# A change to a kernel

A Trainium2 kernel in raw Bass. Each change is traced through the code before it is run; then its result is given, and at the end why.

## The inputs

From the reference program:

~~~python
kernel_name = 'mk_gnn_preln_d1_gnn_r16_673c24'
~~~

The reference program's inputs, by name, type and shape:

~~~text
x: float32 [1024, 512]
src: int32 [16384]
dst: int32 [16384]
L0_gnn_cond: float32 [16, 256, 512]
L0_gnn_bn_w: float32 [512]
L0_gnn_bn_b: float32 [512]
L0_gnn_gcn_in_w: float32 [512, 512]
L0_gnn_gcn_in_b: float32 [512]
L0_gnn_gcn_out_w: float32 [512, 512]
L0_gnn_gcn_out_b: float32 [512]
L0_gnn_Wq: float32 [4, 512, 512]
L0_gnn_Wk: float32 [4, 512, 512]
L0_gnn_Wv: float32 [4, 512, 512]
L0_gnn_Wo: float32 [4, 512, 512]
L0_gnn_ln2_w: float32 [4, 512]
L0_gnn_ln2_b: float32 [4, 512]
L0_gnn_ln3_w: float32 [4, 512]
L0_gnn_ln3_b: float32 [4, 512]
L0_gnn_geglu_w: float32 [4, 512, 4096]
L0_gnn_geglu_b: float32 [4, 4096]
L0_gnn_ffo_w: float32 [4, 2048, 512]
L0_gnn_ffo_b: float32 [4, 512]
~~~

## The kernel

This version passes the check below. Parts that the changes do not touch are left out, as marked.

~~~python
import concourse.bass as bass
from concourse import mybir
from contextlib import ExitStack
def gnn_preln_kernel(
    nc: bass.Bass,
    x: bass.AP,
    src: bass.AP,
    dst: bass.AP,
    condT: bass.AP,
    pieces: bass.AP,
    cols: bass.AP,
    rows: bass.AP,
    out: bass.AP,
):
# ... lines 15 to 21 left out
    P = 128
    N, D = x.shape
    NT, KC = N // P, D // P
    GROUPS = condT.shape[0]
    M = condT.shape[3] // 2
    PAIRS = 4
    E = src.shape[0] * src.shape[1]
    CHUNKS = E // P
    HALF = N // 2
# ... lines 31 to 34 left out
    FIRST_PIECES = 10
    COL = {"bn_w": 0, "bn_b": 4, "ln2_w": 8, "ln2_b": 24, "ln3_w": 40, "ln3_b": 56, "geglu_b": 72}
    EPS = 1e-5
    FLUSHES = 3
    FLUSH = (CHUNKS + NT - 1) // FLUSHES
    SLOTS = CHUNKS + NT
    RING = 8
    DIGIT, MID_LOW, MID_HIGH = 5776.0, 2880.0, 2880.0
    SHIFT, MINUS = 545.0, -238.5
# ... lines 44 to 51 stand in the diff
        def sem(name):
            return ctx.enter_context(nc.semaphore(name))
        stage = sb("stage", [P, 2, 1024], f32)
        oT_hi = sb("oT_hi", [P, PAIRS, P], f32r)
        oT_lo = sb("oT_lo", [P, PAIRS, P], f32r)
        o_full = sb("o_full", [P, PAIRS, P], f32)
        full = sb("full", [P, 2, D], f32)
        bias_row = sb("bias_row", [P, D], f32)
        cols_sb = sb("cols_sb", [P, cols.shape[1]], f32)
        ident = sb("ident", [P, P], f32)
# ... lines 62 to 73 left out
        x_mv = sb("x_mv", [P, NT, 2], f32)
        x_veps = sb("x_veps", [P, NT], f32)
        x_rstd = sb("x_rstd", [P, NT], f32)
        index = sb("index", [P, 1], f32)
# ... lines 78 to 93 left out
        (h,), (oh_s, oh_d, iota0, iota1, shift, minus, before, ones16, ind, ge, per_col, need_row) = overlay(
            [("h", [P, NT, D], f32)],
            [("oh_s", [P, RING, P], f16), ("oh_d", [P, RING, HALF], f16), ("iota0", [P, SLOTS], f16),
             ("iota1", [P, HALF], f16), ("shift", [P, HALF], f16), ("minus", [P, P], f16),
             ("before", [P, P], f16), ("ones16", [P, P], f16), ("ind", [P, NT, P], f16),
             ("ge", [P, SLOTS], f16), ("per_col", [P, NT], f16), ("need_row", [P, P], f16)])
# ... lines 100 to 102 left out
        (w_lo,), (_, dig_l, xs_b) = overlay(
            [("w_lo", [P, 4, KC, D], f32r)],
            [("over_wq_lo", [P, KC, D], f32), ("dig_l", [P, NT, HALF], f32), ("xs_b", [P, NT // 2, D], f32)])
        (at_hi,), cond, xT3 = overlay(
            [("at_hi", [P, NT, N], f32r)],
            [(f"cond{s}_{part}", [P, KC, 2 * M], f32r) for s in range(2) for part in ("hi", "lo")],
            [(f"xT3{s}_{part}", [P, KC, HALF], f32r) for s in range(2) for part in ("hi", "lo")])
        cond_hi, cond_lo, xT3_hi, xT3_lo = cond[0::2], cond[1::2], xT3[0::2], xT3[1::2]
        (at_lo,), (counts,), (z1, x1), (v_hi, v_lo), (wg_hi, wg_lo) = overlay(
            [("at_lo", [P, NT, N], f32r)],
            [("counts", [P, NT, N], f32)],
            [("z1", [P, NT, D], f32), ("x1", [P, NT, D], f32)],
            [("v_hi", [P, 2, 4, D], f32r), ("v_lo", [P, 2, 4, D], f32r)],
            [("wg_hi", [P, 2, KC, 2, 256], f32r), ("wg_lo", [P, 2, KC, 2, 256], f32r)])
        (x0T,), (xs_2,), (kT_hi, kT_lo, pT), (wf_hi, wf_lo) = overlay(
            [("x0T", [P, KC, N], f32)],
            [("xs_2", [P, NT, D], f32)],
            [("kT_hi", [P, 2 * M], f32r), ("kT_lo", [P, 2 * M], f32r),
             ("pT", [P, 4, 2, P], f32r)],
            [("wf_hi", [P, 2, 2, D], f32r), ("wf_lo", [P, 2, 2, D], f32r)])
        (d_low, d_high), (xs_hi,), (pe_, pn, q_sb, z2, xT2_hi, xT2_lo), (f0_hi, f0_lo) = overlay(
            [("d_low", [P, CHUNKS, 32], f16), ("d_high", [P, CHUNKS, 32], f16)],
            [("xs_hi", [P, NT, D], f32r)],
            [("p_exp", [P, 2, M], f32), ("p_norm", [P, 2, M], f32), ("q_sb", [P, D], f32),
             ("z2", [P, D], f32), ("xT2_hi", [P, KC, P], f32r), ("xT2_lo", [P, KC, P], f32r)],
            [("f0_hi", [P, 2, N], f32r), ("f0_lo", [P, 2, N], f32r)])
        (c_in,), (xs_lo,), (z3,), (f1_hi, f1_lo) = overlay(
            [("c_in", [P, 2, KC * 2 * M], f32)],
            [("xs_lo", [P, NT, D], f32r)],
            [("z3", [P, NT, D], f32)],
            [("f1_hi", [P, 2, N], f32r), ("f1_lo", [P, 2, N], f32r)])
        (ends_i, low_i, pay, d5, pos, chunk, lane, srt, bank_i), (qbd_hi, qbd_lo), (gel, ff) = overlay(
            [("ends_i", [P, 2, CHUNKS], i32), ("low_i", [P, CHUNKS], i32), ("pay", [P, 2, CHUNKS], f32),
             ("d5", [P, 2, CHUNKS], f16), ("pos", [P, CHUNKS], f32), ("chunk", [P, CHUNKS], f32),
             ("lane", [P, CHUNKS], f32), ("srt", [P, 4, SLOTS], f32), ("bank_i", [P, SLOTS], i32)],
            [("qbd_hi", [P, PAIRS, 2, P], f32r), ("qbd_lo", [P, PAIRS, 2, P], f32r)],
            [("gel", [P, 2, D], f32), ("ff", [P, 2, D], f32)])
        yT_hi = w_hi[:, 1:3].rearrange("p a c n -> p (a c n)").rearrange("p (k n) -> p k n", n=N)
# ... lines 141 to 146 stand in the diff
        def xs_of(use, t):
            return xs_2[:, t, :] if use else (xs_a, xs_b)[t // (NT // 2)][:, t % (NT // 2), :]
        ps = ctx.enter_context(nc.psum_tensor("ps", [P, 8, 512], f32))
        sums = ps[:, :, :].rearrange("p a n -> p (a n)")
        K_BANK, V_BANK, S_BANK, T_BANK, PV_BANK, X_BANK, Y_BANK = 0, 1, 2, 3, 4, 6, 7
        cond_s = [nc.dram_tensor(f"cond_{part}_s", [GROUPS, P, KC * 2 * M], f32, kind="Internal").ap()
                  for part in ("hi", "lo")]
        at_s = [nc.dram_tensor(f"at_{part}_s", [P, NT * N], f32, kind="Internal").ap()
                for part in ("hi", "lo")]
        res_s = nc.dram_tensor("res_s", [N, D], f32, kind="Internal").ap()
# ... lines 157 to 160 left out
        cond_out = [sem("cond_out0"), sem("cond_out1")]
        cond_in = [sem("cond_in0"), sem("cond_in1")]
        res_out = [sem("res_out0"), sem("res_out1")]
        res_in = [sem("res_in0"), sem("res_in1")]
        at_out, at_in, out_done = sem("at_out"), sem("at_in"), sem("out_done")
        waited = sem("waited")
        const_ok, iota_ok, before_ok = sem("const_ok"), sem("iota_ok"), sem("before_ok")
# ... lines 168 to 173 stand in the diff
        ln = sem("ln")
        rs = sem("rs")
        x_ln, x_rs, x1_ok = sem("x_ln"), sem("x_rs"), sem("x1_ok")
        x0_ok, res_ok, x0_mm, x0T_ok = sem("x0_ok"), sem("res_ok"), sem("x0_mm"), sem("x0T_ok")
        bn_ok, bnf_ok, y_hi, y_lo = sem("bn_ok"), sem("bnf_ok"), sem("y_hi"), sem("y_lo")
        c_hi, c_lo = sem("c_hi"), sem("c_lo")
# ... lines 180 to 186 stand in the diff
            sem("g_mm"), sem("xs_ok"), sem("xs_hi_ok"), sem("xs_lo_ok"), sem("agg_mm"), sem("gcn_ok"))
        hT_mm = sem("hT_mm")
        w_hi_ok, w_ok = sem("w_hi_ok"), sem("w_ok")
        k_mm, k_hi_ok, k_ok = sem("k_mm"), sem("k_hi_ok"), sem("k_ok")
# ... lines 191 to 209 left out
        def bits(ap):
            return ap.bitcast(f32)
# ... lines 212 to 214 left out
        def attn_place(part, which, half):
            return (w_hi, w_lo)[part][:, which, 2 * half:2 * half + 2, :].rearrange("p k n -> p (k n)")
# ... lines 217 to 225 left out
        def _(sp):
            sp.dma_start(ends_i[:, 0, :], src).then_inc(ends_in, 16)
            sp.dma_start(ends_i[:, 1, :], dst).then_inc(ends_in, 16)
            for half in range(2):
                r = slice(half * NT // 2, (half + 1) * NT // 2)
                sp.dma_start(x1[:, r, :], x.rearrange("(t p) d -> p t d", p=P)[:, r, :]).then_inc(x_in[half], 16)
            sp.dma_start(cols_sb[:, :], cols).then_inc(cols_in, 16)
            sp.dma_start(bias_row[:, :], rows[0:1, :].partition_broadcast(P)).then_inc(row_in, 16)
            def piece(n, slot, first=False):
                if not first:
                    sp.wait_ge(w_ok, n - 1)
                sp.dma_start(stage[:, slot, :], pieces[n]).then_inc(stage_in[slot], 16)
            piece(0, 0, True)
            piece(1, 1, True)
            sp.dma_start(c_in[:, 0, :], condT[0].rearrange("p k n -> p (k n)")).then_inc(c_in_in[0], 16)
            for g in range(GROUPS):
                s = g % 2
                if g + 1 < GROUPS:
                    if g:
                        sp.wait_ge(c_lo, g)
                    sp.dma_start(c_in[:, 1 - s, :], condT[g + 1].rearrange("p k n -> p (k n)"))\
                      .then_inc(c_in_in[1 - s], 16)
                sp.wait_ge(c_lo, g + 1)
                for part, buf in zip(cond_s, (cond_hi, cond_lo)):
                    sp.dma_start(part[g], bits(buf[s][:, :, :].rearrange("p k n -> p (k n)"))).then_inc(cond_out[s], 16)
                if g in (1, 2):
                    r = slice((g - 1) * NT // 2, g * NT // 2)
                    sp.wait_ge(x1_ok, g * NT // 2)
                    sp.dma_start(res_s.rearrange("(t p) d -> p t d", p=P)[:, r, :], x1[:, r, :])\
# ... lines 255 to 265 stand in the diff
                    sp.dma_start(bits(buf[slot][:, :, :].rearrange("p k n -> p (k n)")), part[g])\
                      .then_inc(cond_in[slot], 16)
            sp.wait_ge(at_out, 32)
            sp.wait_ge(agg_half, 1)
            load_cond(0, 0)
            sp.wait_ge(agg_mm, NT)
# ... lines 272 to 274 left out
            with sp.Fori(0, L) as l:
# ... lines 276 to 279 left out
                with sp.Fori(0, MG // 2) as j:
                    for a in range(2):
                        for r in range(4):
                            n = FIRST_PIECES + PIECES * l + 8 * j + 4 * a + r
                            sp.wait_ge(w_ok, n - 1)
                            sp.dma_start(stage[:, r % 2, :], pieces[n]).then_inc(stage_in[r % 2], 16)
# ... lines 286 to 292 left out
            for part, buf in zip(at_s, (at_hi, at_lo)):
                sp.dma_start(bits(buf[:, :, :].rearrange("p t n -> p (t n)")), part).then_inc(at_in, 16)
            sp.wait_ge(w_ok, FIRST_PIECES + PIECES * L)
            for half, buf in enumerate((w_hi, w_lo)):
                r = slice(half * NT // 2, (half + 1) * NT // 2)
                sp.dma_start(bits(buf[:, 3]), res_s.rearrange("(t p) d -> p t d", p=P)[:, r, :])\
# ... lines 299 to 303 left out
            for s in range(2):
                sp.wait_ge(res_out[s], 16)
                sp.wait_ge(cond_out[s], 32 * GROUPS // 2)
        @block.gpsimd
        def _(pool):
            pool.sem_inc(f_ok, 2)
            pool.sem_inc(x3_ok, 2)
            pool.memset(ident[:, :], 0.0).then_inc(const_ok, 1)
            pool.memset(mhalf[:, :], -0.5).then_inc(const_ok, 1)
            pool.wait_ge(const_ok, 2)
            pool.affine_select(out=ident[:, :], in_=ident[:, :], compare_op=ALU.not_equal, fill=1.0, base=0,
                               pattern=[[-1, P]], channel_multiplier=1).then_inc(const_ok, 1)
# ... lines 316 to 322 stand in the diff
            pool.memset(shift[:, :], SHIFT).then_inc(const_ok, 1)
            pool.memset(minus[:, :], MINUS).then_inc(const_ok, 1)
            def rsqrt(k):
                wait_apart(pool, ln, 2 * k + 2)
                pool.tensor_scalar(veps[:, :], mv[:, 1:2], EPS, None, ALU.add).then_inc(rs, 1)
                pool.wait_ge(rs, 2 * k + 1)
                pool.tensor_tensor(rstd[:, :], veps[:, :], mhalf[:, 0:1], ALU.pow).then_inc(rs, 1)
            def w_low(n, slot, hi, lo):
                pool.wait_ge(w_hi_ok, n + 1)
                pool.tensor_tensor(lo, stage[:, slot, :], bits(hi), ALU.subtract).then_inc(w_ok, 1)
            for half in range(2):
                r = slice(half * NT // 2, (half + 1) * NT // 2)
                pool.wait_ge(x_ln, NT * half + NT)
# ... lines 336 to 349 stand in the diff
                                   ALU.subtract).then_inc(d_apart_ok, 1)
            pool.wait_ge(d5_ok, 1)
# ... lines 352 to 372 stand in the diff
            def xs_split(use, step):
                for t in range(0, NT, step):
                    pool.wait_ge(xs_hi_ok, NT * use + t + 1)
# ... lines 376 to 398 stand in the diff
                def x2_low(g):
                    pool.wait_ge(x2_hi_ok, GROUPS * l + g + 1)
                    pool.tensor_tensor(xT2_lo[:, :, :].rearrange("p k n -> p (k n)"), full[:, 0, :],
                                       bits(xT2_hi[:, :, :].rearrange("p k n -> p (k n)")),
                                       ALU.subtract).then_inc(x2_ok, 1)
# ... lines 404 to 411 left out
                def x3_low(t):
                    r = slice(t % 4 * P, (t % 4 + 1) * P)
                    pool.wait_ge(x3_hi_ok, NT * l + t + 1)
                    pool.tensor_tensor(xT3_lo[t // 4][:, :, r],
                                       full[:, t % 2, :].rearrange("p (k n) -> p k n", n=P),
                                       bits(xT3_hi[t // 4][:, :, r]), ALU.subtract).then_inc(x3_ok, 1)
                def f_low(j, a, s):
                    half, c = s // 2, s % 2
                    pool.wait_ge(f_hi_ok, 32 * l + 8 * j + 4 * a + s + 1)
                    pool.tensor_tensor(f_lo[a][:, c, half * HALF:(half + 1) * HALF], ff[:, s % 2, :],
                                       bits(f_hi[a][:, c, half * HALF:(half + 1) * HALF]),
                                       ALU.subtract).then_inc(f_ok, 1)
                def weights_low(j, a, s):
                    w_low(FIRST_PIECES + PIECES * l + 8 * j + 4 * a + 2 + s, s % 2,
# ... lines 426 to 456 left out
            for t in range(NT):
                pool.wait_ge(y_hi, KC + t + 1)
                pool.tensor_tensor(yT_lo[:, :, t * P:(t + 1) * P],
                                   full[:, t % 2, :].rearrange("p (k n) -> p k n", n=P),
                                   bits(yT_hi[:, :, t * P:(t + 1) * P]), ALU.subtract).then_inc(y_lo, 1)
            xs_split(1, 2)
        @block.scalar
        def _(act):
            def w_high(n, slot, place):
                wait_apart(act, stage_in[slot], 8 * n + (16 if slot == 0 else 8))
                act.activation(place, stage[:, slot, :], ACT.Copy).then_inc(w_hi_ok, 1)
# ... lines 468 to 472 left out
            def cond_high(g):
                s = g % 2
                if g >= 2:
                    act.wait_ge(cond_out[s], 32 * (g // 2))
                act.wait_ge(c_in_in[s], 16 * (g // 2 + 1))
                act.activation(cond_hi[s][:, :, :].rearrange("p k n -> p (k n)"), c_in[:, s, :], ACT.Copy)\
                    .then_inc(c_hi, 1)
            cond_high(0)
            cond_high(1)
            for n in range(2):
                w_high(n, n, attn_place(0, 0, n))
# ... lines 484 to 488 left out
            for k in range(KC):
                act.wait_ge(bn_ok, 3)
                if k:
                    act.wait_ge(y_lo, k)
                act.activation(full[:, :, :].rearrange("p a n -> p (a n)"), x0T[:, k, :], ACT.Identity,
                               scale=bn[:, k:k + 1], bias=bn[:, KC + k:KC + k + 1]).then_inc(bnf_ok, 1)
                act.wait_ge(bnf_ok, k + 1)
                act.activation(yT_hi[:, k, :], full[:, :, :].rearrange("p a n -> p (a n)"), ACT.Copy)\
                    .then_inc(y_hi, 1)
# ... lines 498 to 509 stand in the diff
                    act.wait_ge(a_round, NT * f + t + 1)
                    act.activation(place[t], place[t], ACT.Copy, bias=-ROUND).then_inc(a_digit, 1)
# ... lines 512 to 538 stand in the diff
                    act.wait_ge(v_mm, u + 1)
                    act.activation(v_hi[:, slot, mc, :], ps[:, bank, :], ACT.Copy).then_inc(v_hi_ok, 1)
                def k_high(u):
                    act.wait_ge(k_mm, u + 1)
                    act.activation(kT_hi[:, :], ps[:, K_BANK, :], ACT.Copy).then_inc(k_hi_ok, 1)
                def x2_high(g):
                    act.wait_ge(full2_ok, g + 1)
                    act.activation(xT2_hi[:, :, :].rearrange("p k n -> p (k n)"), full[:, 0, :], ACT.Copy)\
# ... lines 547 to 550 left out
                def q_high(g):
                    act.wait_ge(qt_mm, g + 1)
                    for e in range(2):
                        r = slice(64 * e, 64 * e + 64)
# ... lines 555 to 561 left out
                def x3_high(t):
                    act.wait_ge(t3_mm, NT * l + t + 1)
                    wait_apart(act, x3_ok, NT * l + t + 1)
                    for k in range(KC):
                        last = act.activation(full[:, t % 2, k * P:(k + 1) * P],
# ... lines 567 to 664 left out
            act.wait_ge(w_ok, FIRST_PIECES + PIECES * L)
            for t in range(NT):
                act.wait_ge(bnf_ok, KC + t + 1)
                act.activation(yT_hi[:, :, t * P:(t + 1) * P],
                               full[:, t % 2, :].rearrange("p (k n) -> p k n", n=P), ACT.Copy)\
                    .then_inc(y_hi, 1)
# ... lines 671 to 673 left out
        def _(dve):
            dve.sem_inc(o_part_ok, 2)
            dve.sem_inc(h_att, 1)
            def norm_stats(k, parts):
                for n, part in enumerate(parts):
                    st = dve.bn_stats(stats[:, n, :], part)
# ... lines 680 to 695 left out
            for b in range(NT):
                last = dve.tensor_scalar(ind[:, b, :], blk_i, float(b), None, ALU.is_equal)
            last.then_inc(ind_ok, 1)
            dve.wait_ge(ends_ok, 4)
# ... lines 700 to 707 stand in the diff
                for t in tiles:
                    dve.bn_stats(x_stats[:, t, :], x1[:, t, :]).then_inc(x_ln, 1)
                dve.wait_ge(x_ln, NT * half + NT // 2)
                for t in tiles:
# ... lines 712 to 719 stand in the diff
            dve.wait_ge(col_ok, 1)
            dve.wait_ge(before_ok, 1)
            dve.tensor_tensor(upto, before[:, :].unsqueeze(1).broadcast_to([P, NT, P]),
                              per_col[:, :].unsqueeze(2).broadcast_to([P, NT, P]), ALU.mult).then_inc(upto_ok, 1)
            dve.wait_ge(n_mm, 1)
            dve.tensor_scalar(need[0:NT, :], ps[0:NT, 1, 0:1], (P - 1) / 2, 1.0 / P, ALU.add, ALU.mult)\
# ... lines 726 to 729 left out
            dve.tensor_scalar(need[0:NT, :], need[0:NT, :], ROUND, None, ALU.add).then_inc(need_ok, 1)
# ... lines 731 to 734 left out
            dve.tensor_scalar(need_row[0:NT, :], need[0:NT, 0:1].broadcast_to([NT, P]), ROUND, None, ALU.subtract)\
# ... lines 736 to 739 left out
            dve.tensor_scalar(start_c[:, :], ps[:, 1, NT:2 * NT], float(P), None, ALU.mult).then_inc(start_ok, 1)
# ... lines 741 to 745 left out
            for b in range(NT):
                last = dve.scalar_tensor_tensor(pos_in[:, b, :], ps[:, 2 + b // 4, b % 4 * P:(b % 4 + 1) * P],
                                                start_c[:, b:b + 1], ind[:, b, :], ALU.add, ALU.mult)
            last.then_inc(pos_ok, 1)
            dve.wait_ge(pos_ok, 1)
            dve.tensor_reduce(pos[:, :], pos_in.rearrange("p b c -> p c b"), AX.X, ALU.add).then_inc(pos_ok, 1)
            dve.wait_ge(pos_ok, 2)
            dve.tensor_scalar(chunk[:, :], pos[:, :], 1.0 / P, -(P - 1) / 2 / P, ALU.mult, ALU.add).then_inc(pos_ok, 1)
            dve.wait_ge(pos_ok, 3)
            dve.tensor_scalar(chunk[:, :], chunk[:, :], ROUND, None, ALU.add).then_inc(pos_ok, 1)
            dve.wait_ge(pos_ok, 4)
            dve.tensor_scalar(chunk[:, :], chunk[:, :], ROUND, None, ALU.subtract).then_inc(pos_ok, 1)
            dve.wait_ge(pos_ok, 5)
# ... lines 759 to 764 stand in the diff
                    .then_inc(x1_ok, 1)
            def batch_stats():
                dve.wait_ge(x0T_ok, NT)
                for k in range(KC):
                    for half in range(2):
                        last = dve.bn_stats(x_stats[:, 2 * k + half, :], x0T[:, k, half * HALF:(half + 1) * HALF])
                    last.then_inc(b_ln, 1)
                dve.wait_ge(b_ln, KC)
                for k in range(KC):
                    dve.bn_aggr(x_mv[:, k, :], x_stats[:, 2 * k:2 * k + 2, :].rearrange("p a s -> p (a s)"))\
                        .then_inc(b_ln, 1)
            def batch_scale():
# ... lines 777 to 779 left out
                dve.tensor_tensor(sc, x_rstd[:, 0:KC], cols_sb[:, COL["bn_w"]:COL["bn_w"] + KC], ALU.mult)\
                    .then_inc(bn_ok, 1)
                dve.wait_ge(bn_ok, 1)
                dve.tensor_tensor(sh, x_mv[:, 0:KC, 0], sc, ALU.mult).then_inc(bn_ok, 1)
                dve.wait_ge(bn_ok, 2)
                dve.tensor_tensor(sh, cols_sb[:, COL["bn_b"]:COL["bn_b"] + KC], sh, ALU.subtract).then_inc(bn_ok, 1)
            def scatter(c):
                if c >= RING:
                    dve.wait_ge(oh_used, c - RING + 1)
                dve.tensor_scalar(oh_s[:, c % RING, :], iota0[:, 0:P], lane[:, c:c + 1], None, ALU.is_equal)
                for a in range(2):
# ... lines 791 to 799 stand in the diff
                    dve.tensor_scalar(ge[0:NT, :], iota0[0:NT, :], first_c[0:NT, 0:1], None, ALU.is_ge)\
                        .then_inc(ge_ok, 1)
                if c == 19:
                    batch_scale()
                if c in range(20, 20 + 4 * NT, 4):
                    x_sum((c - 20) // 4)
                if c == 55:
                    dve.wait_ge(ge_mm, 1)
                    dve.tensor_scalar(bank_i[0:1, :], ps[0:1, 3, 0:SLOTS], float(HALF), -float(HALF),
                                      ALU.mult, ALU.add).then_inc(bank_ok, 1)
                if c == 92:
                    dve.wait_ge(deg_mm, 1)
                    for q in range(4):
                        last = dve.tensor_scalar(deg[32 * q:32 * q + 32, :], ps[0:32, 2, q:32:4], 1.0, None, ALU.add)
                    last.then_inc(deg_ok, 1)
            to, of, w, upper = (srt[:, n, :] for n in range(4))
            dve.wait_ge(oh_used, CHUNKS)
            dve.tensor_scalar(upper, ps[:, 0, 0:SLOTS], HALF + 1.0, None, ALU.is_ge).then_inc(srt_ok, 1)
# ... lines 818 to 820 left out
            dve.scalar_tensor_tensor(to, upper, -float(HALF), ps[:, 0, 0:SLOTS], ALU.mult, ALU.add).then_inc(srt_ok, 1)
            dve.scalar_tensor_tensor(w, upper, DIGIT - 1.0, w, ALU.mult, ALU.add).then_inc(srt_ok, 1)
            dve.wait_ge(srt_ok, 5)
            def one_hots(j):
                n = CHUNKS + j
                dve.wait_ge(oh_used, n - RING + 1)
                dve.tensor_scalar(oh_s[:, n % RING, :], iota0[:, 0:P], of[:, j:j + 1], w[:, j:j + 1],
                                  ALU.is_equal, ALU.mult)
                dve.tensor_scalar(oh_d[:, n % RING, :], iota1[:, :], to[:, j:j + 1], None, ALU.is_equal)\
                    .then_inc(oh_ok, 1)
            def take_low(f, t):
                dve.wait_ge(a_digit, NT * f + t + 1)
                if f == 0:
# ... lines 834 to 848 stand in the diff
                    if j // FLUSH == 1:
                        for half in range(2):
# ... lines 851 to 862 stand in the diff
                    a_low_odd(t - 1)
            a_low_odd(NT - 1)
            def gcn(use):
                if use:
                    for half in range(2):
                        for t in range(half * NT // 2, (half + 1) * NT // 2):
                            dve.wait_ge(g_mm, NT * use + t + 1)
                            dve.tensor_scalar(xs_of(use, t), ps[:, t, :], dinv[:, t:t + 1], None, ALU.mult)\
                                .then_inc(xs_ok, 1)
                        for t in range(half * NT // 2 + 1, (half + 1) * NT // 2, 2):
                            dve.wait_ge(xs_hi_ok, NT * use + t + 1)
                            dve.tensor_tensor(xs_lo[:, t, :], xs_of(use, t), bits(xs_hi[:, t, :]), ALU.subtract)\
                                .then_inc(xs_lo_odd, 1)
                dve.wait_ge(row_in, 16 if use == 0 else 16 * (L + 2))
                for t in range(NT):
                    dve.wait_ge(agg_mm, NT * use + t + 1)
                    dve.scalar_tensor_tensor(h[:, t, :], ps[:, t, :], dinv[:, t:t + 1], bias_row[:, :],
                                             ALU.mult, ALU.add).then_inc(gcn_ok, 1)
                    if use:
# ... lines 882 to 884 left out
                        dve.tensor_tensor(h[:, t, :], h[:, t, :], bits((w_hi, w_lo)[half][:, 3, t % (NT // 2), :]),
                                          ALU.add).then_inc(res_ok, 1)
            gcn(0)
            dve.wait_ge(gcn_ok, NT)
            with dve.Fori(0, L) as l:
                norm0 = 2 * NT * l
                def v_low(u, mc, slot, bank=V_BANK):
                    dve.wait_ge(v_hi_ok, u + 1)
                    dve.tensor_tensor(v_lo[:, slot, mc, :], ps[:, bank, :], bits(v_hi[:, slot, mc, :]),
                                      ALU.subtract).then_inc(v_ok, 1)
# ... lines 895 to 967 left out
                def residual(g, k):
                    dve.wait_ge(wo_mm, GROUPS * l + g + 1)
                    dve.tensor_tensor(h[:, g, :], h[:, g, :], ps[:, Y_BANK, :], ALU.add).then_inc(h_att, 1)
                    wait_apart(dve, h_att, GROUPS * l + g + 2)
                    norm_stats(k, [h[:, g, :]])
                def z3_of(g, k):
                    norm_wait(k)
                    dve.tensor_scalar(z3[:, g, :], h[:, g, :], mv[:, 0:1], rstd[:, 0:1],
                                      ALU.subtract, ALU.mult).then_inc(z3_ok, 1)
                    dve.wait_ge(z3_ok, GROUPS * l + g + 1)
                    dve.tensor_tensor(h[:, g, :], h[:, g, :], bias_row[:, :], ALU.add).then_inc(h_bias, 1)
                def z2_of(g, k):
                    norm_wait(norm0 + k)
                    dve.tensor_scalar(z2[:, :], h[:, g, :], mv[:, 0:1], rstd[:, 0:1],
                                      ALU.subtract, ALU.mult).then_inc(z2_ok, 1)
# ... lines 983 to 1010 left out
                def mlp_step(j, a, s):
# ... lines 1012 to 1015 left out
                    dve.scalar_tensor_tensor(
                        ff[:, s % 2, :], ps[:, step_bank(j, a, s, 0), :],
                        cols_sb[:, bass.ds(COL["geglu_b"] + 32 * l + 4 * j + 2 * a + c, 1)],
                        gel[:, s % 2, :], ALU.add, ALU.mult).then_inc(ff_ok, 1)
# ... lines 1020 to 1042 left out
            for t in range(NT):
                dve.wait_ge(hT_mm, t + 1)
                if t >= 2:
                    dve.wait_ge(y_lo, KC + t - 1)
                dve.tensor_copy(full[:, t % 2, :], ps[:, t, :]).then_inc(bnf_ok, 1)
            gcn(1)
        @block.tensor
        def _(pe):
            def product(bank, steps, first=True, last=True):
                n = len(steps)
                for i, (l_hi, l_lo, r_hi, r_lo) in enumerate(steps):
                    pe.matmul(bank, l_hi, r_hi, start=(first and i == 0), stop=False)
                    pe.matmul(bank, l_hi, r_lo, start=False, stop=False)
                    end = pe.matmul(bank, l_lo, r_hi, start=False, stop=(last and i == n - 1))
                return end
# ... lines 1058 to 1062 left out
            def x_transpose(t):
                pe.wait_ge(x0_ok, t + 1)
# ... lines 1065 to 1071 left out
            pe.wait_ge(before_ok, 1)
            pe.wait_ge(upto_ok, 1)
            for half in range(2):
                part = slice(4 * half, 4 * half + 4)
# ... lines 1076 to 1088 left out
            def g_product(t, bank):
                r = slice(t * P, (t + 1) * P)
                product(ps[:, bank, :], [(yT_hi[:, k, r], yT_lo[:, k, r], w_hi[:, 0, k, :], w_lo[:, 0, k, :])
                                         for k in range(KC)]).then_inc(g_mm, 1)
            for c in range(CHUNKS):
                pe.wait_ge(oh_ok, c + 1)
                pe.matmul(ps[:, 0, 0:2 * SLOTS], oh_s[:, c % RING, :], oh_d[:, c % RING, 0:2 * SLOTS],
                          start=(c == 0), stop=(c == CHUNKS - 1)).then_inc(oh_used, 1)
# ... lines 1097 to 1100 left out
                if c in range(48, 80):
                    if c == 48:
                        pe.wait_ge(d_oh_ok, 2)
                    for e in range(4 * (c - 48), 4 * (c - 48) + 4):
                        last = pe.matmul(ps[0:32, 2, 0:32], d_low[:, e, :], d_high[:, e, :], start=(e == 0),
                                         stop=(e == CHUNKS - 1))
                    if c == 79:
                        last.then_inc(deg_mm, 1)
                if c in range(96, 96 + 4 * NT, 4):
                    t = (c - 96) // 4
                    if t == 0:
                        pe.wait_ge(y_lo, KC)
                        pe.wait_ge(w_ok, 2)
                        pe.wait_ge(x0T_ok, NT)
                    if t >= 4:
                        pe.wait_ge(xs_ok, t - 3)
                    g_product(t, 4 + t % 4)
            def open_sums(f):
# ... lines 1119 to 1126 stand in the diff
            pe.wait_ge(const_ok, 6)
            for j in range(FLUSH * FLUSHES):
                if j % FLUSH == 0:
                    open_sums(j // FLUSH)
                if j % RING == 0:
                    _, at = nc.values_load_multi_w_load_instructions(
                        bank_i[0:1, j:j + RING], engines=[mybir.EngineType.PE], min_val=0, max_val=N // P * HALF - HALF,
                        skip_runtime_bounds_check_because="a count of blocks, 1 to 8, times 512 less 512")
                n = CHUNKS + j
                pe.wait_ge(oh_ok, n + 1)
# ... lines 1137 to 1164 stand in the diff
                def k_product(u, p, slot):
                    r = slice(p * P, (p + 1) * P)
                    product(ps[:, K_BANK, :], [(w_hi[:, 1, k, r], w_lo[:, 1, k, r],
                                                cond_hi[slot][:, k, :], cond_lo[slot][:, k, :])
                                               for k in range(KC)]).then_inc(k_mm, 1)
                def v_product(u, mc, slot, bank=V_BANK):
                    if u is not None:
                        pe.wait_ge(v_ok, u)
                    r = slice(mc * P, (mc + 1) * P)
                    product(ps[:, bank, :], [(cond_hi[slot][:, k, r], cond_lo[slot][:, k, r],
                                                w_hi[:, 2, k, :], w_lo[:, 2, k, :])
                                               for k in range(KC)]).then_inc(v_mm, 1)
                def s_product(u, g, p):
# ... lines 1178 to 1180 left out
                    for b in range(2):
                        r = slice(b * M, (b + 1) * M)
                        last = product(ps[:, S_BANK, r], [(qbd_hi[:, p, b, :], qbd_lo[:, p, b, :],
# ... lines 1184 to 1246 left out
                def unit(u, g, p, par, last=False, first=False, opens_last=False, group0=False):
# ... lines 1248 to 1264 left out
                    if p == 2 and last:
                        t3(3)
                        pe.wait_ge(w_ok, FIRST_PIECES + PIECES * l + 2)
# ... lines 1268 to 1284 left out
                    if p == 3 and last:
                        t3(5)
                        mlp_product(0, 0, 0, 1, slice(2 * P, HALF)).then_inc(u_mm, 1)
# ... lines 1288 to 1297 left out
                pe.wait_ge(w_ok, PIECES * l + FIRST_PIECES)
# ... lines 1299 to 1317 left out
                def mlp_up(j, a):
                    pe.wait_ge(w_ok, FIRST_PIECES + PIECES * l + 8 * j + 4 * a + 1)
                    for s in range(4):
                        mlp_step(j, a, s)
                def mlp_down(j, a, first=False):
                    pe.wait_ge(w_ok, FIRST_PIECES + PIECES * l + 8 * j + 4 * a + 3)
# ... lines 1324 to 1343 left out
                mlp_product(0, 0, 2, 1, slice(2 * P, HALF)).then_inc(u_mm, 1)
# ... lines 1345 to 1358 left out
            pe.wait_ge(w_ok, FIRST_PIECES + PIECES * L)
            for t in range(NT):
                pe.wait_ge(y_lo, KC + t + 1)
# ... lines 1362 to 1364 left out
def _arrays(inputs):
    import numpy as np
    a = {n.replace("L0_gnn_", ""): np.asarray(v) for n, v in inputs.items()}
    D = a["x"].shape[1]
    P, L = 128, a["Wq"].shape[0]
# ... lines 1370 to 1401 left out
~~~

## The check

Each version is built for the chip and then run in the instruction-level simulator with its race detector on. The run must end, and the outputs must be finite and agree with the reference within bounds. A version can fail by a data race, a semaphore race, a deadlock, NaN or inf, wrong values, a read of memory that it has not written, or a refusal by the build. The simulator fills memory that was never written with NaN and refuses most reads of bytes that still belong to an earlier tile. The race detector takes semaphore waits and drains, with what follows from them, as order. Queue order serves between TensorE's matmuls and transposes, except in the row-tile case below; on another engine it does not order a compute instruction's write after an earlier compute instruction's read, whatever the distance. It also counts as data races, when nothing orders them, two engines on one PSUM bank and 32-partition quadrant, reads included; two matmuls from different row tiles of one tiling mode into one bank and quadrant; and two Pool instructions in which different Q7 cores both read or both write the same 16 partitions, the cores being counted from each operand's start partition. A wait on an engine's compute instruction covers its earlier compute instructions. Most reads of SBUF or PSUM bytes last written under another tensor's name are refused, padding included.

## Change 1, to the kernel above

~~~diff
--- before.py
+++ after.py
@@ -44,8 +44,8 @@
     ROUND = 1.5 * 2.0 ** 23
     Q_SCALE = 0.125
     assert NT == GROUPS and L * 32 == 128 and FLUSH * FLUSHES == CHUNKS + NT - 1 and CHUNKS == P
-    assert P * SHIFT * MINUS == -(MID_LOW + DIGIT * MID_HIGH) and FLUSH * P <= 2 * MID_LOW
-    assert FLUSH * P * DIGIT - DIGIT * MID_HIGH - MID_LOW < 2.0 ** 24 and MID_LOW + DIGIT * MID_HIGH < 2.0 ** 24
+    assert P * SHIFT * MINUS == -(MID_LOW + DIGIT * MID_HIGH) and FLUSH * P + 1 <= 2 * MID_LOW + 1
+    assert (FLUSH * P + 1) * DIGIT - DIGIT * MID_HIGH - MID_LOW < 2.0 ** 24 and MID_LOW + DIGIT * MID_HIGH < 2.0 ** 24
     with ExitStack() as ctx:
         def sb(name, shape, dt, where=ctx):
             return where.enter_context(nc.sbuf_tensor(name, shape, dt))
@@ -141,6 +141,8 @@
         yT_lo = w_lo[:, 1:3].rearrange("p a c n -> p (a c n)").rearrange("p (k n) -> p k n", n=N)
         f_hi, f_lo = [f0_hi, f1_hi], [f0_lo, f1_lo]
         pos_in = dig_h[:, 0:2, :].rearrange("p a (c n) -> p (a c) n", n=P)
+        strip = ind[:, :, :].rearrange("p b n -> p (b n)")[:, 0:HALF + 3 * P]
+        one_of = [ind[:, 3, :], ind[:, 7, :]]
         upto = dig_l[:, 0, :].bitcast(f16).rearrange("p (b n) -> p b n", n=P)
         d5_i = dig_l[:, 1, 0:2 * CHUNKS].bitcast(i32).rearrange("p (a n) -> p a n", a=2)
         blk_i = dig_l[:, 2, 0:CHUNKS].bitcast(i32)
@@ -168,6 +170,7 @@
         ends_ok, ind_ok, d5_ok, pay_ok = sem("ends_ok"), sem("ind_ok"), sem("d5_ok"), sem("pay_ok")
         col_mm, col_ok, upto_ok, n_mm, need_ok = (sem("col_mm"), sem("col_ok"), sem("upto_ok"), sem("n_mm"),
                                                   sem("need_ok"))
+        strip_ok, a_acc = sem("strip_ok"), sem("a_acc")
         start_mm, start_ok, rank_mm, pos_ok = sem("start_mm"), sem("start_ok"), sem("rank_mm"), sem("pos_ok")
         ge_ok, ge_mm, bank_ok, srt_ok = sem("ge_ok"), sem("ge_mm"), sem("bank_ok"), sem("srt_ok")
         d_apart_ok, d_sq_ok, d_oh_ok, b_ln, b_rs = sem("d_apart_ok"), sem("d_sq_ok"), sem("d_oh_ok"), sem("b_ln"), sem("b_rs")
@@ -180,7 +183,6 @@
         oh_ok, oh_used, a_hi, a_lo = sem("oh_ok"), sem("oh_used"), sem("a_hi"), sem("a_lo")
         a_round, a_digit, a_low, a_add, a_dec = (sem("a_round"), sem("a_digit"), sem("a_low"), sem("a_add"),
                                                  sem("a_dec"))
-        a_self = sem("a_self")
         a_lo_odd, xs_lo_odd, agg_half = sem("a_lo_odd"), sem("xs_lo_odd"), sem("agg_half")
         deg_mm, deg_ok, dinv_ok = sem("deg_mm"), sem("deg_ok"), sem("dinv_ok")
         g_mm, xs_ok, xs_hi_ok, xs_lo_ok, agg_mm, gcn_ok = (
@@ -255,11 +257,16 @@
                       .then_inc(res_out[g - 1], 16)
             for n in range(2, 4):
                 piece(n, n % 2)
+            for n in range(4, 6):
+                piece(n, n % 2)
+            sp.wait_ge(a_hi, NT)
+            sp.dma_start(at_s[0], bits(at_hi[:, :, :].rearrange("p t n -> p (t n)"))).then_inc(at_out, 16)
+            for n in range(6, 8):
+                piece(n, n % 2)
             sp.wait_ge(a_lo, NT // 2)
             sp.wait_ge(a_lo_odd, NT // 2)
-            for part, buf in zip(at_s, (at_hi, at_lo)):
-                sp.dma_start(part, bits(buf[:, :, :].rearrange("p t n -> p (t n)"))).then_inc(at_out, 16)
-            for n in range(4, FIRST_PIECES):
+            sp.dma_start(at_s[1], bits(at_lo[:, :, :].rearrange("p t n -> p (t n)"))).then_inc(at_out, 16)
+            for n in range(8, FIRST_PIECES):
                 piece(n, n % 2)
             def load_cond(g, slot):
                 for part, buf in zip(cond_s, (cond_hi, cond_lo)):
@@ -316,7 +323,7 @@
             pool.memset(ones16[:, :], 1.0).then_inc(const_ok, 1)
             pool.iota(iota0[:, :], pattern=[[1, SLOTS]], base=0, channel_multiplier=0,
                       allow_small_or_imprecise_dtypes=True).then_inc(iota_ok, 1)
-            pool.iota(index[:, :], pattern=[[1, 1]], base=0, channel_multiplier=1,
+            pool.iota(index[:, :], pattern=[[1, 1]], base=1, channel_multiplier=1,
                       allow_small_or_imprecise_dtypes=True).then_inc(iota_ok, 1)
             pool.iota(iota1[:, :], pattern=[[1, HALF]], base=1, channel_multiplier=0,
                       allow_small_or_imprecise_dtypes=True).then_inc(iota_ok, 1)
@@ -336,14 +343,6 @@
                 pool.tensor_scalar(x_veps[:, r], x_mv[:, r, 1], EPS, None, ALU.add).then_inc(x_rs, 1)
                 pool.wait_ge(x_rs, 2 * half + 1)
                 pool.tensor_tensor(x_rstd[:, r], x_veps[:, r], mhalf[:, r], ALU.pow).then_inc(x_rs, 1)
-            def cond_low(g):
-                s = g % 2
-                if g >= 2:
-                    pool.wait_ge(cond_out[s], 32 * (g // 2))
-                pool.wait_ge(c_hi, g + 1)
-                pool.tensor_tensor(cond_lo[s][:, :, :].rearrange("p k n -> p (k n)"), c_in[:, s, :],
-                                   bits(cond_hi[s][:, :, :].rearrange("p k n -> p (k n)")), ALU.subtract)\
-                    .then_inc(c_lo, 1)
             def d_apart(which, out):
                 pool.tensor_tensor(out[:, :, :], d5[:, which, :].unsqueeze(2).broadcast_to([P, CHUNKS, 32]),
                                    iota0[:, 0:32].unsqueeze(1).broadcast_to([P, CHUNKS, 32]),
@@ -352,21 +351,12 @@
             pool.wait_ge(iota_ok, 1)
             d_apart(0, d_low)
             d_apart(1, d_high)
-            cond_low(0)
             pool.wait_ge(b_ln, 2 * KC)
             pool.tensor_scalar(x_veps[:, 0:KC], x_mv[:, 0:KC, 1], EPS, None, ALU.add).then_inc(b_rs, 1)
             pool.wait_ge(b_rs, 1)
             pool.tensor_tensor(x_rstd[:, 0:KC], x_veps[:, 0:KC], mhalf[:, 0:KC], ALU.pow).then_inc(b_rs, 1)
-            for n in range(2):
-                w_low(n, n, attn_place(0, 0, n), attn_place(1, 0, n))
-            for k in range(KC):
-                pool.wait_ge(y_hi, k + 1)
-                pool.tensor_tensor(yT_lo[:, k, :], full[:, :, :].rearrange("p a n -> p (a n)"),
-                                   bits(yT_hi[:, k, :]), ALU.subtract).then_inc(y_lo, 1)
             pool.wait_ge(deg_ok, 1)
             pool.tensor_tensor(dinv[:, :], deg[:, :], mhalf[:, :], ALU.pow).then_inc(dinv_ok, 1)
-            for g in range(1, GROUPS):
-                cond_low(g)
             def zero_q():
                 pool.memset(bits(qbd_hi[:, :, :, :]), 0.0).then_inc(qb_zero, 1)
                 pool.memset(bits(qbd_lo[:, :, :, :]), 0.0).then_inc(qb_zero, 1)
@@ -376,23 +366,21 @@
                     pool.tensor_tensor(xs_lo[:, t, :], xs_of(use, t), bits(xs_hi[:, t, :]), ALU.subtract)\
                         .then_inc(xs_lo_ok, 1)
             pool.wait_ge(c_lo, GROUPS)
+            pool.wait_ge(a_digit, 1)
             xs_split(0, 1)
             for t in range(NT):
                 pool.wait_ge(a_digit, NT + t + 1)
                 pool.tensor_tensor(counts[:, t, HALF:N], counts[:, t, HALF:N], dig_h[:, t, :], ALU.add)\
                     .then_inc(a_add, 1)
-                pool.wait_ge(a_low, NT + t + 1)
-                pool.tensor_tensor(counts[:, t, 0:HALF], counts[:, t, 0:HALF], dig_l[:, t, :], ALU.add)\
-                    .then_inc(a_add, 1)
-                own = slice(t * P, (t + 1) * P)
-                pool.wait_ge(a_add, 2 * t + 2)
-                pool.tensor_tensor(counts[:, t, own], counts[:, t, own], ident[:, :], ALU.add).then_inc(a_self, 1)
+            pool.wait_ge(oh_ok, CHUNKS + FLUSH * FLUSHES)
+            for n in range(2, 4):
+                w_low(n, n % 2, attn_place(0, 0, n % 2), attn_place(1, 0, n % 2))
             for t in range(0, NT, 2):
                 pool.wait_ge(a_hi, t + 1)
                 pool.tensor_tensor(at_lo[:, t, :], counts[:, t, :], bits(at_hi[:, t, :]), ALU.subtract)\
                     .then_inc(a_lo, 1)
             zero_q()
-            for n in range(2, FIRST_PIECES):
+            for n in range(4, FIRST_PIECES):
                 w_low(n, n % 2, attn_place(0, (n - 2) // 2, n % 2), attn_place(1, (n - 2) // 2, n % 2))
             with pool.Fori(0, L) as l:
                 norm0 = 2 * NT * l
@@ -498,12 +486,20 @@
             def xs_high(use, t):
                 act.wait_ge(xs_ok, NT * use + t + 1)
                 act.activation(xs_hi[:, t, :], xs_of(use, t), ACT.Copy).then_inc(xs_hi_ok, 1)
-            act.wait_ge(dinv_ok, 1)
-            for t in range(NT):
+            def xs_of_g(t):
                 act.wait_ge(g_mm, t + 1)
                 act.activation(xs_of(0, t), ps[:, 4 + t % 4, :], ACT.Identity, scale=dinv[:, t:t + 1])\
                     .then_inc(xs_ok, 1)
                 xs_high(0, t)
+            for g in range(2, 6):
+                cond_high(g)
+            act.wait_ge(dinv_ok, 1)
+            for t in range(4):
+                xs_of_g(t)
+            cond_high(6)
+            for t in range(4, NT):
+                xs_of_g(t)
+            cond_high(7)
             def a_digits(f):
                 place = [counts[:, t, HALF:N] if f == 0 else dig_h[:, t, :] for t in range(NT)]
                 def fix(t):
@@ -512,27 +508,25 @@
                 act.wait_ge(oh_used, CHUNKS + FLUSH * (f + 1))
                 for t in range(NT):
                     if f == 2:
-                        act.wait_ge(a_add, 2 * t + 2)
+                        act.wait_ge(a_add, t + 1)
                     act.activation(place[t], ps[:, t, :], ACT.Copy, bias=ROUND, scale=1 / DIGIT).then_inc(a_round, 1)
                     if t:
                         fix(t - 1)
                 fix(NT - 1)
-            for g in range(2, 6):
-                cond_high(g)
             for half in range(2):
                 act.wait_ge(res_out[half], 16)
             a_digits(0)
-            for g in range(6, GROUPS):
-                cond_high(g)
-            for f in range(1, FLUSHES):
-                a_digits(f)
+            for n in range(2, 4):
+                w_high(n, n % 2, attn_place(0, 0, n % 2))
+            a_digits(1)
+            a_digits(2)
             for s in range(2):
                 act.wait_ge(cond_out[s], 32 * GROUPS // 2)
             for t in range(NT):
                 act.wait_ge(a_dec, t + 1)
                 act.activation(at_hi[:, t, :], counts[:, t, :], ACT.Copy).then_inc(a_hi, 1)
             act.wait_ge(xs_lo_ok, NT)
-            for n in range(2, FIRST_PIECES):
+            for n in range(4, FIRST_PIECES):
                 w_high(n, n % 2, attn_place(0, (n - 2) // 2, n % 2))
             with act.Fori(0, L) as l:
                 def v_high(u, mc, slot, bank=V_BANK):
@@ -700,8 +694,8 @@
             dve.tensor_copy(d5[:, :, :], d5_i).then_inc(d5_ok, 1)
             dve.tensor_scalar(pay[:, 0, :], ends_i[:, 1, :], 1.0, None, ALU.add).then_inc(pay_ok, 1)
             dve.tensor_copy(pay[:, 1, :], low_i[:, :]).then_inc(pay_ok, 1)
-            dve.wait_ge(iota_ok, 2)
-            dve.tensor_scalar(before[:, :], iota0[:, 0:P], index[:, 0:1], None, ALU.is_gt).then_inc(before_ok, 1)
+            dve.wait_ge(iota_ok, 3)
+            dve.tensor_scalar(before[:, :], iota1[:, 0:P], index[:, 0:1], None, ALU.is_gt).then_inc(before_ok, 1)
             def x_stats_of(half):
                 tiles = range(half * NT // 2, (half + 1) * NT // 2)
                 dve.wait_ge(x_in[half], 16)
@@ -712,8 +706,9 @@
                     dve.bn_aggr(x_mv[:, t, :], x_stats[:, t, :]).then_inc(x_ln, 1)
             def z1_of(t):
                 dve.wait_ge(x_rs, 2 * (t // (NT // 2)) + 2)
-                dve.tensor_scalar(z1[:, t, :], x1[:, t, :], x_mv[:, t, 0:1], x_rstd[:, t:t + 1],
-                                  ALU.subtract, ALU.mult).then_inc(x0_ok, 1)
+                dve.scalar_tensor_tensor(z1[:, t, :], x1[:, t, :], x_mv[:, t, 0:1],
+                                         x_rstd[:, t:t + 1].broadcast_to([P, D]),
+                                         ALU.subtract, ALU.mult).then_inc(x0_ok, 1)
             x_stats_of(0)
             dve.wait_ge(col_mm, 1)
             dve.tensor_copy(per_col[:, :], ps[:, 0, 0:NT]).then_inc(col_ok, 1)
@@ -759,6 +754,10 @@
             dve.scalar_tensor_tensor(lane[:, :], chunk[:, :], -float(P), pos[:, :], ALU.mult, ALU.add)\
                 .then_inc(pos_ok, 1)
             dve.wait_ge(pos_ok, 6)
+            dve.memset(strip[:, 0:3 * P], 0.0).then_inc(strip_ok, 1)
+            dve.tensor_scalar(strip[:, 3 * P:], iota1[:, :], index[:, 0:1], None, ALU.is_equal).then_inc(strip_ok, 1)
+            dve.tensor_scalar(one_of[1], iota1[:, 0:P], index[:, 0:1], DIGIT, ALU.is_equal, ALU.mult)\
+                .then_inc(strip_ok, 1)
             def x_sum(t):
                 dve.wait_ge(x0_ok, t + 1)
                 dve.scalar_tensor_tensor(x1[:, t, :], z1[:, t, :], 0.0, x1[:, t, :], ALU.max, ALU.add)\
@@ -791,9 +790,31 @@
                     last = dve.tensor_scalar(oh_d[:, c % RING, a * SLOTS:(a + 1) * SLOTS], iota0[:, :],
                                              chunk[:, c:c + 1], pay[:, a, c:c + 1], ALU.is_equal, ALU.mult)
                 last.then_inc(oh_ok, 1)
+            def cond_low(g):
+                s = g % 2
+                if g >= 2:
+                    dve.wait_ge(cond_out[s], 32 * (g // 2))
+                dve.wait_ge(c_hi, g + 1)
+                dve.tensor_tensor(cond_lo[s][:, :, :].rearrange("p k n -> p (k n)"), c_in[:, s, :],
+                                  bits(cond_hi[s][:, :, :].rearrange("p k n -> p (k n)")), ALU.subtract)\
+                    .then_inc(c_lo, 1)
+            def first_w_low(n):
+                dve.wait_ge(w_hi_ok, n + 1)
+                dve.tensor_tensor(attn_place(1, 0, n), stage[:, n, :], bits(attn_place(0, 0, n)), ALU.subtract)\
+                    .then_inc(w_ok, 1)
+            def y_low(k):
+                dve.wait_ge(y_hi, k + 1)
+                dve.tensor_tensor(yT_lo[:, k, :], full[:, :, :].rearrange("p a n -> p (a n)"),
+                                  bits(yT_hi[:, k, :]), ALU.subtract).then_inc(y_lo, 1)
             dve.wait_ge(pay_ok, 2)
             for c in range(CHUNKS):
                 scatter(c)
+                if c in (26, 33, 40, 47):
+                    y_low((26, 33, 40, 47).index(c))
+                if c in (14, 17):
+                    first_w_low((14, 17).index(c))
+                if c in range(51, 122, 10):
+                    cond_low((c - 51) // 10)
                 if c == 7:
                     batch_stats()
                 if c == 11:
@@ -834,15 +855,16 @@
                     dve.scalar_tensor_tensor(counts[:, t, 0:HALF], counts[:, t, HALF:N], -DIGIT, ps[:, t, :],
                                              ALU.mult, ALU.add).then_inc(a_low, 1)
                 else:
-                    if f == 2:
-                        dve.wait_ge(a_add, 2 * t + 2)
                     dve.scalar_tensor_tensor(dig_l[:, t, :], dig_h[:, t, :], -DIGIT, ps[:, t, :],
                                              ALU.mult, ALU.add).then_inc(a_low, 1)
+            def add_low(t):
+                dve.wait_ge(a_low, NT + t + 1)
+                dve.tensor_tensor(counts[:, t, 0:HALF], counts[:, t, 0:HALF], dig_l[:, t, :], ALU.add)\
+                    .then_inc(a_acc, 1)
             def a_low_odd(t):
                 dve.wait_ge(a_hi, t + 1)
                 dve.tensor_tensor(at_lo[:, t, :], counts[:, t, :], bits(at_hi[:, t, :]), ALU.subtract)\
                     .then_inc(a_lo_odd, 1)
-            dve.wait_ge(iota_ok, 3)
             for j in range(FLUSH * FLUSHES):
                 one_hots(j)
                 if j >= FLUSH and j % FLUSH == RING - 1:
@@ -851,12 +873,17 @@
                             dve.wait_ge(res_out[half], 16)
                     for t in range(NT):
                         take_low(j // FLUSH - 1, t)
+                        if j // FLUSH == 2 and t:
+                            add_low(t - 1)
+                    if j // FLUSH == 2:
+                        add_low(NT - 1)
             for t in range(NT):
                 take_low(FLUSHES - 1, t)
                 low, high = counts[:, t, 0:HALF], counts[:, t, HALF:N]
-                dve.wait_ge(a_self, t + 1)
+                dve.wait_ge(a_add, t + 1)
                 dve.scalar_tensor_tensor(high, dig_h[:, t, :], FLUSHES * MID_HIGH, high, ALU.add, ALU.add)
                 dve.wait_ge(a_low, NT * FLUSHES - NT + t + 1)
+                dve.wait_ge(a_acc, t + 1)
                 dve.scalar_tensor_tensor(low, dig_l[:, t, :], FLUSHES * MID_LOW, low, ALU.add, ALU.add)\
                     .then_inc(a_dec, 1)
                 if t in (2, 4, 6):
@@ -1119,8 +1146,12 @@
                 for t in range(NT):
                     if f:
                         pe.wait_ge(a_low, NT * f - NT + t + 1)
-                    pe.matmul(ps[:, t, :], minus[:, :], shift[:, :], start=True, stop=True)
+                    pe.matmul(ps[:, t, :], minus[:, :], shift[:, :], start=True, stop=(f > 0))
+                    if f == 0:
+                        at = 3 * P - t % 4 * P
+                        pe.matmul(ps[:, t, :], one_of[t // 4], strip[:, at:at + HALF], start=False, stop=True)
             pe.wait_ge(srt_ok, 5)
+            pe.wait_ge(strip_ok, 3)
             pe.wait_ge(xs_ok, NT)
             pe.wait_ge(deg_ok, 1)
             pe.wait_ge(bank_ok, 1)
@@ -1137,28 +1168,32 @@
                 pe.matmul(sums[:, bass.ds(at[j % RING], HALF)], oh_s[:, n % RING, :], oh_d[:, n % RING, :],
                           start=False, stop=False, skip_group_check=True).then_inc(oh_used, 1)
             def aggregate(use):
-                for half in range(2):
+                def one(s, t):
+                    r = slice(t * P, (t + 1) * P)
+                    return product(ps[:, t, :], [(at_hi[:, s, r], at_lo[:, s, r], xs_hi[:, s, :], xs_lo[:, s, :])],
+                                   first=(s == 0), last=(s == NT - 1))
+                def has(s):
+                    if use:
+                        pe.wait_ge((xs_lo_ok, xs_lo_odd)[s % 2], (NT if s % 2 == 0 else 0) + s // 2 + 1)
+                    else:
+                        pe.wait_ge((a_lo, a_lo_odd)[s % 2], s // 2 + 1)
+                        pe.wait_ge(xs_lo_ok, s + 1)
+                for s in range(NT // 2):
+                    has(s)
                     for t in range(NT):
-                        r = slice(t * P, (t + 1) * P)
-                        if not half:
+                        if s == 0:
                             if use:
                                 pe.wait_ge(xs_ok, NT * use + t + 1)
                             else:
                                 pe.wait_ge(a_low, NT * FLUSHES - NT + t + 1)
-                        for s in range(half * NT // 2, (half + 1) * NT // 2):
-                            if not t:
-                                if use:
-                                    pe.wait_ge((xs_lo_ok, xs_lo_odd)[s % 2], (NT if s % 2 == 0 else 0) + s // 2 + 1)
-                                else:
-                                    pe.wait_ge((a_lo, a_lo_odd)[s % 2], s // 2 + 1)
-                                    pe.wait_ge(xs_lo_ok, s + 1)
-                            last = product(ps[:, t, :],
-                                           [(at_hi[:, s, r], at_lo[:, s, r], xs_hi[:, s, :], xs_lo[:, s, :])],
-                                           first=(s == 0), last=(s == NT - 1))
-                        if half:
-                            last.then_inc(agg_mm, 1)
-                    if not half:
-                        last.then_inc(agg_half, 1)
+                        last = one(s, t)
+                last.then_inc(agg_half, 1)
+                for s in range(NT // 2, NT):
+                    has(s)
+                for t in range(NT):
+                    for s in range(NT // 2, NT):
+                        last = one(s, t)
+                    last.then_inc(agg_mm, 1)
             aggregate(0)
             pe.wait_ge(gcn_ok, NT)
             with pe.Fori(0, L) as l:
~~~

### Trace

1. The hunks in order, with no judgement.
 - Asserts: FLUSH*P grows by 1 for the self loop.
 - Views `strip` and `one_of` lie on `ind`. Semaphores `strip_ok` and `a_acc` come in, `a_self` goes.
 - SP: `at_s[0]` and `at_s[1]` leave separately, with pieces 4 to 7 issued between.
 - Pool: `index` gets base 1. `cond_low`, `w_low` 0 and 1, `yT_lo`, the low add and the identity add leave. `w_low` 2 and 3 move forward behind `oh_ok`.
 - ACT: `cond_high(2..5)` go before `dinv_ok`, `cond_high(6)` after `xs_of_g(3)`, `cond_high(7)` after `xs_of_g(7)`. `w_high` 2 and 3 go between `a_digits(0)` and `a_digits(1)`. The `a_add` threshold becomes t+1.
 - DVE: `before` reads `iota1`. `z1_of` becomes `scalar_tensor_tensor`. Three writes fill `strip` and `one_of[1]`. `y_low`, `first_w_low` and `cond_low` are placed in the scatter loop. `add_low` is new.
 - PE: a second matmul in `open_sums(0)`, a `strip_ok` wait, and a new loop order in `aggregate`.

2. Constants. N = 1024, HALF = 512, NT = GROUPS = 8, CHUNKS = 128, FLUSH = 135 // 3 = 45. FLUSH*P + 1 = 5761 and 2*2880 + 1 = 5761, so the first assert holds. The second gives 5761*5776 - 5776*2880 - 2880 = 16637776, below 16777216. The low digit sits at most 2881 from its middle, under DIGIT/2 = 2888. The asserts and the digit split hold.

3. Self loop. Is the one put in the right column? `strip[:, 3P:]` is 1 where n+1 == p+1. With `at = 3 * P - t % 4 * P`, column n of the operand is 1 for n = (t%4)*128 + k.
 - `one_of[0]` is `ind[:, 3, :]`, which is strip columns 384 to 511: an identity. `one_of[1]` is 5776 times identity, exact in f16 because 5776 is a multiple of 4.
 - t = 0 gives 1 at column m. t = 5 gives DIGIT at column 128+m, a count of one in the high half. The largest operand end is 384+512 = 896, the width of `strip`.
 - The second matmul has `start=False` after a `start=True` on the whole bank, so by the Trainium skill's PSUM page it adds.

4. Who orders `strip` against old reads of `ind`? The DVE read in `pos_in` is followed by waits on `pos_ok` up to 6. PE readers, if any, stand in omitted lines. PE waits `strip_ok, 3` before it reads. `before` waits `iota_ok` 3, which covers `index` and `iota1`, and the shift by one on both sides cancels. No fault on the printed lines.

5. `z1_of`: (x1 - mean) * rstd, with in1 a step-0 broadcast of an SBUF column. Both tensor inputs start at partition 0. Legal for VectorE, same values.

6. `w_ok` now has two incrementers. Can a wait be met by the wrong one? DVE gives 1 and 2 at c = 14 and 17. Pool's `w_low(2)` comes after `pool.wait_ge(oh_ok, CHUNKS + FLUSH * FLUSHES)`, which is 263 = 128 + 135, later on DVE than both. Ordered. Its target `w_lo[:, 0]` lies over the reserved `over_wq_lo`, apart from `dig_l` and `xs_b`. ACT's `w_high(2)` overwrites `w_hi[:, 0]` after `a_digits(0)` has waited `oh_used` 173, past every `g_product`. Closed.

7. `y_low` on DVE writes `yT_lo`, over `dig_l`, whose views `d5_i` and `blk_i` DVE read earlier. `y_low(0)` waits `y_hi` 1, ACT's write came after `bn_ok` 3, and that came from DVE after those reads. Ordered. At c = 26, ACT needs only `bn_ok` from c = 19, so nothing blocks. Later k wait `y_lo` from c = 26, 33 and 40, each in turn.

8. `cond_low` in the scatter loop. `range(51, 122, 10)` is 51, 61, 71, 81, 91, 101, 111, 121, for g = 0 to 7. Each call follows `scatter(c)` in its trip, so `oh_ok` stands at c+1 when it waits `c_hi` g+1.
 - g = 0, 1 (c = 51, 61): `cond_high(0)` and `cond_high(1)` ran early.
 - g = 2 (c = 71): `cond_high(2)` needs `cond_out[0]` 32 and `c_in_in[0]` 32. SP gives both after `c_lo` 1. Its `x1_ok` 4 arrives at c = 32.
 - g = 3, 4, 5: `cond_high(3)`, `(4)` and `(5)` need `c_lo` 2, 3 and 4, from c = 61, 71 and 81. They precede `dinv_ok`, so c = 91 and c = 101 are served.

9. g = 6 at c = 111 waits `c_hi` 7. ACT reaches `cond_high(6)` after `xs_of_g(3)`, which needs `g_mm` 4. PE runs `g_product(3)` at c = 96 + 12 = 108, needing `oh_ok` 109. DVE has given 112. `dinv_ok` follows `deg_ok` from c = 92. `cond_high(6)` also needs `cond_out[0]` 96 and `c_in_in[0]` 64, both after `c_lo` 5 from c = 91. Served.

10. g = 7 at c = 121 waits `c_hi` 8. Only `cond_high(7)` gives the eighth increment, and it stands after `for t in range(4, NT): xs_of_g(t)`. `xs_of_g(7)` does `act.wait_ge(g_mm, t + 1)`, which is 8.
 - PE issues `g_product(t, ...)` for `c in range(96, 96 + 4 * NT, 4)`, so t = 7 belongs to c = 124. In that trip PE first does `pe.wait_ge(oh_ok, c + 1)`, which is 125.
 - DVE stands in trip 121 with `oh_ok` at 122. `scatter(124)` comes after `cond_low(7)` in its queue.

11. Can another increment break the ring? `oh_ok` comes only from `scatter` and `one_hots`, both DVE and both later. `g_mm` comes from `g_product` in PE order, and t = 6 at c = 120 leaves it at 7. Before the change `cond_low` ran on Pool, so DVE never waited on `c_hi` in this loop. The ring is DVE on `c_hi` 8, ACT on `g_mm` 8, PE on `oh_ok` 125, back to DVE. It closes on every schedule.

12. The rest, briefly. `add_low(t)` reads `dig_l` before `take_low(2, t)` rewrites it. The rewrite waits `a_digit` 17+t, behind `oh_used` 263 and so behind the adds. SP's `at_s[0]` store waits `a_hi` 8. In `aggregate`, each bank still starts at s = 0 and ends at s = 7. None of these fails before trip 121.

13. Weighing: the arithmetic, the `strip` aliasing and the shared `w_ok` hold. The wait cycle of steps 10 and 11 is certain and is met during the scatter loop, before any output. The forecast is a hang, with DVE at c = 121, ACT in `xs_of_g(7)` and PE at c = 122.

Verdict before the run: it deadlocks (chance of passing: 3 in 100).

### Result

The version deadlocked.

~~~text
DeadlockException: Deadlock detected!
simulate(): machine quiescent with 54 timeline(s) still parked — deadlock:
  core 0 I-100: parked on SemWait { wait: SyncWait { sync_type: semaphore, id: 162, ant_name: Some("c_lo"), wait_mode: sem_ge_imm, wait_value: Some(8), wait_reg: None }, receive_overhead_ns: 0 }
  core 0 I-2607: parked on SemWait { wait: SyncWait { sync_type: semaphore, id: 161, ant_name: Some("c_hi"), wait_mode: sem_ge_imm, wait_value: Some(8), wait_reg: None }, receive_overhead_ns: 7 }
  core 0 I-339: parked on SemWait { wait: SyncWait { sync_type: semaphore, id: 162, ant_name: Some("c_lo"), wait_mode: sem_ge_imm, wait_value: Some(8), wait_reg: None }, receive_overhead_ns: 8 }
[cut]
~~~

## Trying a fix

Steps 10 and 11 found it. I-2607 waits for `c_hi` 8, which is `cond_low(7)`; two other instructions wait for `c_lo` 8; the message is cut. `cond_high(7)` needs only `c_lo` 6 through SP, so it can precede `xs_of_g(6)`, keeping DVE's schedule.

~~~diff
--- before.py
+++ after.py
@@ -498,7 +498,9 @@
                 xs_of_g(t)
             cond_high(6)
-            for t in range(4, NT):
+            for t in range(4, 6):
                 xs_of_g(t)
             cond_high(7)
+            for t in range(6, NT):
+                xs_of_g(t)
             def a_digits(f):
                 place = [counts[:, t, HALF:N] if f == 0 else dig_h[:, t, :] for t in range(NT)]
~~~

`cond_high(7)` now follows `xs_of_g(5)`, which needs `g_mm` 6 from c = 116 and thus `oh_ok` 117; DVE has given 122 before `cond_low(7)`. Its `cond_out[1]` 96 and `c_in_in[1]` 64 follow `c_lo` 6 from c = 101. `xs_of_g(6)` and `xs_of_g(7)` still precede `a_digits(0)`. The remaining risk is a later fault that the hang hid, in the overlays, the moved weights or left-out lines; the printed orders hold. Chance of passing: 84 in 100.

The patched version passed the check.

The pass confirms that the ring is gone and that it hid no second fault that the check sees; the patched version was not run on a chip. This is a cure: the move gives `cond_high(7)` its turn before the last two `g_mm` waits and adds no wait. It gives up only that `xs_of_g(6)` and `xs_of_g(7)` now stand behind `c_lo` 6. Calling `cond_low(7)` after `scatter(124)` would be another place to mend.

## Why change 1 failed

The rule comes from the code: a queue cannot pass a wait whose increment depends on its own later instruction. Before the change `cond_low` ran on Pool, so the scatter loop had no wait on `c_hi`. `scatter(124)` waits for `oh_used` 117, and on the printed lines of the `g_product` trips that needs ACT only as far as `xs_ok` 1, through `g_product(4)` at c = 112. It did not need ACT to be past `xs_of_g(7)`. A chip run (not run) of the failing version would hang too; the Trainium skill's page on debugging hangs lists unsatisfiable semaphore waits as a cause.

The trace in hindsight. The forecast of the trace was right. Step 10 decided it, and step 11 closed the ring. One false step: step 1 says "with pieces 4 to 7 issued between", but pieces 4 and 5 go before the `at_s[0]` store and only 6 and 7 lie between the two stores. Step 7 names `d5_i` and `blk_i` but leaves out `upto`, a third view on `dig_l`, which PE waits for. Step 4 rests on left-out PE lines for readers of `ind`, and step 7 on left-out ACT lines before `bn_ok`. The patched version, which differs only in where `cond_high(7)` stands in ACT's queue, passed, so both doubts are settled for the simulator.

To carry over. When work moves into another engine's unrolled loop, take each wait's last increment, follow it back through the producer's queue, and compare the trip it needs with the trip in which the wait stands; do this for the last call as well as the first.
